# A change to a kernel

A Trainium2 kernel in raw Bass. Each change is traced through the code before it is run; then its result is given, and at the end why.

## The inputs

The reference program's inputs, by name, type and shape:

~~~text
L0_attn_x: float32 [8, 1024, 256]
L0_attn_Wq: float32 [256, 256]
L0_attn_Wk: float32 [256, 256]
L0_attn_Wv: float32 [256, 256]
L0_attn_Wo: float32 [256, 256]
L0_attn_Wa: float32 [256, 16]
L0_attn_ba: float32 [16]
L0_attn_Wb: float32 [256, 16]
L0_attn_bb: float32 [16]
L0_attn_Wgd: float32 [256, 128]
L0_attn_Wgu: float32 [128, 256]
L0_attn_rms_w: float32 [16, 16]
L0_attn_qcw: float32 [256, 4]
L0_attn_qcb: float32 [256]
L0_attn_kcw: float32 [256, 4]
L0_attn_kcb: float32 [256]
L0_attn_vcw: float32 [256, 4]
L0_attn_vcb: float32 [256]
L0_ffn_gate_w: float32 [256, 8]
L0_ffn_w1: float32 [8, 256, 512]
L0_ffn_b1: float32 [8, 512]
L0_ffn_ln1_g: float32 [8, 512]
L0_ffn_ln1_b: float32 [8, 512]
L0_ffn_w2: float32 [8, 512, 256]
L0_ffn_b2: float32 [8, 256]
L0_ffn_ln_g: float32 [256]
L0_ffn_ln_b: float32 [256]
~~~

## The kernel

This version passes the check below. Parts that the changes do not touch are left out, as marked.

~~~python
from contextlib import ExitStack
import concourse.bass as bass
from concourse import mybir
F32 = mybir.dt.float32
F16 = mybir.dt.float16
I32 = mybir.dt.int32
ALU = mybir.AluOpType
ACT = mybir.ActivationFunctionType
AX = mybir.AxisListType.X
P = 128
B, T, D = 8, 1024, 256
H, DH = 16, 16
E, HID = 8, 512
TB = 128
NB = T // TB
KC = D // P
MC = HID // P
TAPS = 4
HALO = TAPS - 1
GRP = 3 * KC
HB = B // 2
HT = HB * TB
NG = NB * B
NTOK = NG * P
ROWS = 512
TILES = 2 * NTOK // ROWS + E - 1
SLOTS = TILES * ROWS
XW = D + 1
BIG = 32768.0
RING = 4
FRING = 8
UNITS = 2 * GRP + 2 + 2 + 4
STORED = UNITS - 2
CH = 4
NCH = TB // CH
PAIRS = CH * (CH - 1) // 2
PAIRD = PAIRS + CH
QG = 4
NQ = NCH // QG
POOL_TAPS = 3
# ... lines 41 to 54 stand in the diff
NORM_MIN = 1e-12
MAGIC = float(0x5F3759DF)
def bass_delta_moe(nc, x, wqkv, cw, wab, wgd, wgu, wo, gate, w1, w2, b2, rows, cols, out):
    ctx = ExitStack()
    with ctx:
        def sb(name, shape, dt=F32):
            return ctx.enter_context(nc.sbuf_tensor(name, shape, dt))
        def ps(name, shape, dt=F32):
            return ctx.enter_context(nc.psum_tensor(name, shape, dt))
        def sem(name):
            return ctx.enter_context(nc.semaphore(name))
        def dram(name, shape, dt=F32):
            return nc.dram_tensor(name, shape, dt, kind="Internal").ap()
        qkv_dram = dram("qkv_scratch", (NB, 3, B, H * DH, TB))
        ab_dram = dram("ab_scratch", (NB, 2, B, H, TB))
        o_dram = dram("o_scratch", (NB, B, H * DH, TB))
        gate_dram = dram("gate_scratch", (NB, KC, P, B * TB))
        xn_dram = dram("xn_scratch", (NG, P, D))
        xh_dram = dram("xh_scratch", (NG, P, D))
        xs_dram = dram("xs_scratch", (SLOTS, XW))
        ys_dram = dram("ys_scratch", (SLOTS, D))
        ecol_dram = dram("ecol_scratch", (E, P, 2 * MC))
        b1_dram = dram("b1_scratch", (E, HID))
        brow_dram = dram("brow_scratch", (E, 2, HID + D), F16)
        w1_dram = dram("w1_scratch", (E, P, 2 * KC * HID), F16)
        ident = sb("ident", [P, P])
        ident16 = sb("ident16", [P, P], F16)
        tri = sb("tri", [P, P])
        ones = sb("ones", [P, P])
        ones16 = sb("ones16", [2, P], F16)
        below = sb("below", [P, E, E])
        minus_half = sb("minus_half", [P, 1])
        thr = sb("thr", [P, NTOK // ROWS])
        kio = sb("kio", [P, TILES])
        WPW = KC * TAPS * 3 * D
        wp_flat = sb("wp", [P, 2 * WPW], F16)
        wp_hi = wp_flat[:, 0:WPW].rearrange("p (k t c) -> p k t c", k=KC, t=TAPS)
        wp_lo = wp_flat[:, WPW:2 * WPW].rearrange("p (k t c) -> p k t c", k=KC, t=TAPS)
        wab_hi = sb("wab_hi", [P, KC, 2 * H], F16)
        wab_lo = sb("wab_lo", [P, KC, 2 * H], F16)
        wgd_hi = sb("wgd_hi", [P, KC, P], F16)
        wgd_lo = sb("wgd_lo", [P, KC, P], F16)
        wgu_sb = sb("wgu_sb", [P, D])
        wo_sb = sb("wo_sb", [P, KC, D])
        gate_sb = sb("gate_sb", [P, KC, E])
        gate_hi = sb("gate_hi", [P, KC, E], F16)
        gate_lo = sb("gate_lo", [P, KC, E], F16)
# ... lines 102 to 116 left out
        rowpair = row_flat[:, :].rearrange("p (r a w) -> p r a w", r=RING, a=2)
# ... lines 118 to 127 left out
        logits = sb("logits", [P, NG, E])
# ... lines 129 to 133 left out
        shifted = og_parts[:, 0, :].rearrange("p (g e) -> p g e", e=E)
        expd = og_parts[:, 1, :].rearrange("p (g e) -> p g e", e=E)
        tot = og_parts[:, 2, :].rearrange("p (e g) -> p e g", e=E)
        cum = og_parts[:, 3, :].rearrange("p (e g) -> p e g", e=E)
        sel = sb("sel", [P, NG, E])
        comb = sb("comb", [P, NG, E])
        lmax = sb("lmax", [P, NG])
        csum = sb("csum", [P, NG])
        n_e = sb("n_e", [P, E])
# ... lines 143 to 145 left out
        seg = expd.rearrange("p g e -> p (g e)").rearrange("p (e g) -> p e g", e=E)
        cmp_k = logits[:, :, :].rearrange("p g e -> p (g e)")
        etile_f = sb("etile_f", [P, TILES])
        etile = sb("etile", [P, TILES], I32)
        posf = sb("posf", [P, 2, NG])
        posi = sb("posi", [P, 2, NG], I32)
        wsel = sb("wsel", [P, 2, NG])
# ... lines 153 to 175 left out
        delta = sb("delta", [P, DH * DH])
        HG = NG // 4
        cmp_flat = og_parts[:, 2:4, :].rearrange("p a c -> p (a c)").bitcast(F16)
        cmp_gt = cmp_flat[:, 0:HG * E * E].rearrange("p (b e f) -> p b e f", b=HG, e=E)
        cmp_eq = cmp_flat[:, HG * E * E:2 * HG * E * E].rearrange("p (b e f) -> p b e f", b=HG, e=E)
# ... lines 181 to 214 left out
        names = """w_in w1_raw0 w1_raw1 w1_raw2 w1_raw3 w1_ctr_done w1_split w1_out0 w1_out1 ecol_out const_ready wsplit tap_split setup_done tables_done
        b1_ps b1_ready b1_out b1_in brow_split brow_out zero_out dsetup
        x_in0 x_in1 x_in2 x_in3 xn_out0 xn_out1 xn_out2 xn_out3 xh_out0 xh_out1 xh_out2 xh_out3
        xsum xneg xctr xsq xstat xpow xn_ready xhi_ready xlo_ready halo_done tr_full tr_free lg_full lg_free
        u_full u_free gd_ready stage_out0 stage_out1 stage_out2 stage_out3
        heads_in heads_free prepared chain pq_full q_full q_free o_ready o_out
        gmax gexp dgate sel_ready pre_full ddisp pos_ready et_ready
        pair_in0 pair_in1 pair_in2 pair_in3 pair_w scat0 scat1 scat2 scat3
# ... lines 223 to 229 left out
        pair_in_s, scat_s, fx_in_s, ga_s = ring("pair_in"), ring("scat"), ring("fx_in", FRING), ring("ga", FRING)
# ... lines 231 to 235 left out
        N_STORE = NB * STORED
# ... lines 237 to 261 left out
        def _(sp):
# ... lines 263 to 289 left out
            def row_step(n):
                sl = n % RING
                sp.wait_ge(s["xn_ready"], n + 1)
                if n + RING < NG:
# ... lines 294 to 347 left out
            for tau in range(NB):
                for w in range(UNITS):
                    unit_store(tau, w)
                    if tau + 1 < NB and 2 <= w < 2 + B:
# ... lines 352 to 357 left out
                    if tau in (1, 2):
                        k0 = ((tau - 1) * UNITS + w)
                        if k0 == 0:
                            sp.wait_ge(s["tables_done"], 1)
                        if k0 < TILES:
                            sp.dma_start(xs_dram.rearrange("(k c p) w -> k p c w", c=MC, p=P)[k0],
                                         zeros[:, :].rearrange("p (o w) -> p o w", o=1).broadcast_to([P, MC, XW])).then_inc(s["zero_out"], 16)
# ... lines 365 to 370 left out
            sp.wait_ge(s["zero_out"], TILES * 16)
            for sl in range(RING):
                sp.wait_ge(xh_out_s[sl], NG // RING * 16)
                sp.wait_ge(xn_out_s[sl], NG // RING * 16)
            def pair_load(g):
                sl = g % RING
                if g >= RING:
                    sp.wait_ge(scat_s[sl], g // RING * 32)
                for a in range(2):
                    sp.dma_start(rowpair[:, sl, a, 0:D], xh_dram[g]).then_inc(pair_in_s[sl], 16)
            for g in range(NG):
                pair_load(g)
                if g == NG // 2:
                    store_o(1)
                if g == NG - 8:
# ... lines 386 to 390 left out
            sp.wait_ge(s["u_full"], NB * UNITS)
            sp.wait_ge(s["et_ready"], 1)
            for sl in range(RING):
                sp.wait_ge(scat_s[sl], NG // RING * 32)
# ... lines 395 to 422 left out
            for k in range(TILES):
                if k + 2 < TILES:
                    load_rows(k + 2)
                store_y(2 * k)
                if k + 2 < TILES:
# ... lines 428 to 465 left out
            for r in range(2):
                sp.wait_ge(y_out_s[r], TILES * 16)
# ... lines 468 to 474 left out
            for g in range(NG):
                if g + FRING < NG:
# ... lines 477 to 481 left out
                if g % B == HB and g // B + 1 < NB - 1:
                    oT_load(g // B + 1)
                if g % B == 2 and 2 <= g // B + 1 < NB:
                    og_load(g // B + 1)
                if g == G_STORE5:
                    store_o(5)
                if g == G_HEADS7:
                    load_heads(7)
                if g == G_STORE6:
# ... lines 491 to 493 left out
            store_o(NB - 1)
            oT_load(NB - 1)
            for g in range(KEPT, NG):
                out_store(g)
            for sl in range(RING):
                sp.wait_ge(out_s[sl], NG // RING * 16)
        @block.tensor
        def _(pe):
# ... lines 502 to 521 left out
            def unit(tau, w):
# ... lines 523 to 526 left out
                if w < 2 * GRP:
                    g, half = w // 2, w % 2
                    o3 = o_.rearrange("p (b t) -> p b t", b=HB)
                    for n in range(KC * TAPS):
                        k, tap = n // TAPS, n % TAPS
                        r = slice(half * HB, (half + 1) * HB)
# ... lines 533 to 565 left out
            for tau in range(NB):
                pe.wait_ge(s["tr_free"], (tau + 1) * B)
                pe.wait_ge(s["halo_done"], tau + 1)
                pe.wait_ge(s["lg_free"], tau)
# ... lines 570 to 576 left out
                for w in range(UNITS):
                    unit(tau, w)
                    queries(Q_UNITS.get(tau * UNITS + w, 0))
                    if tau + 1 < NB and 2 <= w < 2 + B:
                        transposes((tau + 1) * B + w - 2)
            queries(2 * NQ)
            pe.wait_ge(s["sel_ready"], 1)
            pe.wait_ge(s["u_free"], NB * UNITS)
            pe.wait_ge(s["lg_free"], NB)
            sel_flat = sel[:, :, :].rearrange("p g e -> p (g e)")
            nc.tensor.matmul(h_ps[:, 0, :], tri[:, :], sel_flat, start=True, stop=True)
            nc.tensor.matmul(y_ps[:, :, :].rearrange("p a b -> p (a b)"), ones[:, :], sel_flat, start=True, stop=True).then_inc(s["pre_full"], 1)
            def rows_in(k, j):
                sl = k % 2
                pe.wait_ge(xe_in_s[sl], 16 * (k // 2 + 1))
                if k == 0 and j == 0:
                    pe.wait_ge(s["tr_free"], NG)
# ... lines 594 to 600 left out
            def hidden(u):
                k, hf = u // 2, u % 2
                sl = k % 2
                if hf == 0:
                    pe.wait_ge(s["x_ev"], 2 * k + 2)
                    pe.wait_ge(w1_e_s[sl], 32 * (k // 2 + 1))
                for c in range(2):
                    if u >= 1:
                        pe.wait_ge(s["t_done"], 2 * (u - 1) + c + 1)
                    r = slice((2 * hf + c) * P, (2 * hf + c + 1) * P)
# ... lines 611 to 640 left out
            queries(Q_SCATTER)
# ... lines 642 to 644 left out
            for u in range(2 * TILES):
                turn(u)
                if u + 1 < 2 * TILES:
                    hidden(u + 1)
                if u % 2 == 0 and u // 2 + 1 < TILES:
                    rows_in(u // 2 + 1, 0)
                expert_out(u)
                queries(Q_HALVES.get(u, 0))
                if u % 2 == 0 and u // 2 + 1 < TILES:
                    rows_in(u // 2 + 1, 1)
            pe.wait_ge(s["y_ev"], 4 * TILES)
            pe.wait_ge(s["tables_done"], 1)
            for n in range(NG):
# ... lines 658 to 665 left out
                queries(Q_LAST.get(n, 0))
        @block.scalar
        def _(act):
            A = nc.scalar.activation
            act.wait_ge(s["const_ready"], N_CONST)
            act.wait_ge(s["w_in"], N_IN * 16)
            def stats(n):
# ... lines 673 to 676 left out
                A(junk[:, :], x_in[:, sl, :], ACT.Identity, accum_out=stat[:, sl, 0:1]).then_inc(s["xsum"], 1)
                act.wait_ge(s["xsum"], n + 1)
                A(stat[:, sl, 1:2], stat[:, sl, 0:1], ACT.Copy, scale=-1.0 / D).then_inc(s["xneg"], 1)
                act.wait_ge(s["xneg"], n + 1)
                A(x_in[:, sl, :], x_in[:, sl, :], ACT.Identity, bias=stat[:, sl, 1:2]).then_inc(s["xctr"], 1)
                act.wait_ge(s["xctr"], n + 1)
                A(junk[:, :], x_in[:, sl, :], ACT.Square, accum_out=stat[:, sl, 2:3]).then_inc(s["xsq"], 1)
                act.wait_ge(s["xsq"], n + 1)
                A(stat[:, sl, 3:4], stat[:, sl, 2:3], ACT.Copy, scale=1.0 / D, bias=LN_EPS).then_inc(s["xstat"], 1)
            def norm(n):
# ... lines 687 to 692 left out
                A(xn_row[:, sl, :], x_in[:, sl, :], ACT.Copy, scale=stat[:, sl, 4:5]).then_inc(s["xn_ready"], 1)
                act.wait_ge(s["xn_ready"], n + 1)
                A(xhl[:, sl, 0:D], xn_row[:, sl, :], ACT.Copy).then_inc(s["xhi_ready"], 1)
            def columns(n):
# ... lines 697 to 701 left out
                A(xT[:, tau % 2, :, :, b, HALO:].rearrange("p h k t -> p (h k) t"),
                  xtr_ps[:, :, :, :].rearrange("p h k t -> p (h k) t"), ACT.Copy).then_inc(s["tr_free"], 1)
            def unit(tau, w):
# ... lines 705 to 707 left out
                if 2 * GRP <= w < 2 * GRP + 2:
# ... lines 709 to 711 left out
                    ins = A(gd_sb[:, half, :], o_, ACT.Silu)
                    ins.then_inc(s["u_free"], 1)
                    act.wait_ge(s["u_free"], i + 1)
                    A(stat[:, 0, 5:6], stat[:, 0, 4:5], ACT.Copy).then_inc(s["gd_ready"], 1)
                    return
                st = stage_index(tau, w)
                if st >= RING:
                    act.wait_ge(stage_out_s[st % RING], stage_total(st % RING, st))
                if w < 2 * GRP:
                    A(stage[:, st % RING, :], o_, ACT.Silu, bias=conv_b[:, w // 2:w // 2 + 1]).then_inc(s["u_free"], 1)
                elif w < 2 * GRP + 4:
                    A(stage[0:2 * H, st % RING, :], o_[0:2 * H, :], ACT.Sigmoid, bias=ab_b).then_inc(s["u_free"], 1)
                else:
                    A(stage[:, st % RING, :], o_, ACT.Sigmoid).then_inc(s["u_free"], 1)
            def stage_total(slot, upto):
                n = 0
                for i in range(slot, upto, RING):
                    w = i % STORED
                    n += 32 if 2 * GRP <= w < 2 * GRP + 2 else 16
                return n
            nq = [0]
            def takes(upto):
                while nq[0] < upto:
                    q = nq[0]
                    m = q % NQ
                    act.wait_ge(s["q_full"], q + 1)
                    act.wait_ge(s["chain"], STEPS * QG * (q + 1))
                    A(oj[:, m * QG:(m + 1) * QG, :, :].rearrange("p n j c -> p (n j c)"),
                      q_ps[:, 0:QG * DH * CH], ACT.Copy).then_inc(s["q_free"], 1)
                    nq[0] = q + 1
            for n in range(B + 3):
                if n < B:
                    stats(n)
                if 1 <= n < B + 1:
                    norm(n - 1)
                if n >= 3:
                    columns(n - 3)
            for tau in range(NB):
                act.wait_ge(s["lg_full"], tau + 1)
                A(logits[:, tau * B:(tau + 1) * B, :].rearrange("p b e -> p (b e)"), y_flat_ps[:, 0:B * E], ACT.Copy).then_inc(s["lg_free"], 1)
                for w in range(UNITS):
                    if tau + 1 < NB and 3 <= w < B + 3:
                        columns((tau + 1) * B + w - 3)
                    unit(tau, w)
                    if tau + 1 < NB:
                        nb = (tau + 1) * B
                        if w < B:
                            stats(nb + w)
                        if 1 <= w < B + 1:
# ... lines 761 to 770 stand in the diff
                if k >= 2:
                    act.wait_ge(s["y_ev"], 4 * (k - 1))
                if 0 in js:
                    A(w_slot[:, sl, :], x_e[:, sl, :, D:D + 1].rearrange("p c w -> p (c w)"), ACT.Copy).then_inc(s["wt_done"], 1)
                for j in js:
                    act.wait_ge(s["x_tr"], 2 * k + j + 1)
                    if k >= 2:
                        act.wait_ge(s["h_full"], 4 * (k - 1))
                    A(xt_e[:, sl, j, :, :].rearrange("p h r -> p (h r)"), x_ps[:, :, :].rearrange("p h r -> p (h r)"),
                      ACT.Copy).then_inc(s["x_ev"], 1)
            def squares(u):
                for c in range(2):
                    q = 2 * u + c
                    act.wait_ge(s["h_full"], q + 1)
                    if q >= 8:
                        act.wait_ge(s["r_done"], q - 7)
                    A(junk_e[:, c, :], h_ps[:, c, :], ACT.Square, accum_out=ssq[:, q % 8:q % 8 + 1]).then_inc(s["sq_done"], 1)
                for c in range(2):
                    q = 2 * u + c
                    act.wait_ge(s["r_done"], q + 1)
                    if u >= 1:
                        act.wait_ge(s["t_tr"], 5 * u)
                    A(t_sb[:, c, :], h_ps[:, c, :], ACT.Copy, scale=srstd[:, q % 8:q % 8 + 1]).then_inc(s["t_done"], 1)
            def gelu(u):
                k = u // 2
                sl = k % 2
                if u % 2 == 0:
                    act.wait_ge(w2_e_s[sl], 48 * (k // 2 + 1))
                if u >= 2:
                    act.wait_ge(s["y_full"], 2 * (u - 1))
                for m in range(MC):
                    act.wait_ge(s["t_tr"], 5 * u + (m // 2) * 2 + 3)
                    A(act_sb[:, u % 2, m, :], t_ps[:, m, :], ACT.Gelu, bias=ecol_sb[:, sl, 1, m:m + 1],
                      scale=ecol_sb[:, sl, 0, m:m + 1]).then_inc(s["g_done"], 1)
            def out_ev(u):
                k, hf = u // 2, u % 2
                if u >= 2:
                    act.wait_ge(y_out_s[u % 2], 16 * (u // 2))
                for c in range(2):
                    act.wait_ge(s["y_full"], 2 * u + 2)
                    A(y_sb[:, u % 2, c, :], y_ps[:, c, :], ACT.Copy, scale=w_slot[:, k % 2, 2 * hf + c:2 * hf + c + 1]).then_inc(s["y_ev"], 1)
            act.wait_ge(s["zero_out"], TILES * 16)
            act.wait_ge(s["brow_out"], 16)
            act.wait_ge(s["ecol_out"], 16)
            for r in range(2):
                act.wait_ge(w1_out_s[r], 16 * E // 2)
            act.wait_ge(s["pos_ready"], 1)
            for sl in range(RING):
                act.wait_ge(stage_out_s[sl], stage_total(sl, NB * STORED))
            takes(Q_SCATTER)
            rows_ev(0, (0, 1))
            squares(0)
            for u in range(2 * TILES):
                gelu(u)
                if u + 1 < 2 * TILES:
                    squares(u + 1)
                out_ev(u)
                if u % 2 == 0 and u // 2 + 1 < TILES:
                    rows_ev(u // 2 + 1, (0,))
                takes(Q_HALVES.get(u, 0))
                if u % 2 == 0 and u // 2 + 1 < TILES:
                    rows_ev(u // 2 + 1, (1,))
            def fstats(g):
# ... lines 834 to 836 left out
                A(junk[:, :], f_in(g), ACT.Identity, accum_out=st[:, 0:1]).then_inc(s["fsum"], 1)
                act.wait_ge(s["fsum"], g + 1)
                A(st[:, 1:2], st[:, 0:1], ACT.Copy, scale=-1.0 / D).then_inc(s["fneg"], 1)
                act.wait_ge(s["fneg"], g + 1)
                A(f_in(g), f_in(g), ACT.Identity, bias=st[:, 1:2]).then_inc(s["fctr"], 1)
                act.wait_ge(s["fctr"], g + 1)
                A(junk[:, :], f_in(g), ACT.Square, accum_out=st[:, 2:3]).then_inc(s["fsum2"], 1)
                act.wait_ge(s["fsum2"], g + 1)
                A(st[:, 3:4], st[:, 2:3], ACT.Copy, scale=1.0 / D, bias=LN_EPS).then_inc(s["fvar"], 1)
            def fscale(g):
                sl = g % RING
                act.wait_ge(s["frstd"], g + 1)
                A(f_in(g), f_in(g), ACT.Copy, scale=fstat[:, sl, 4:5]).then_inc(s["z_norm"], 1)
            def fsilu(g):
# ... lines 851 to 853 left out
                A(z_of(g), f_in(g), ACT.Silu).then_inc(s["z_silu"], 1)
            def attention_ev(n):
# ... lines 856 to 858 left out
                A(s_sb[:, n % RING, :], so_ps[n % 2], ACT.Copy).then_inc(s["s_free"], 1)
            for i in range(NG + 2):
                if i < NG:
                    fstats(i)
                if 1 <= i < NG + 1:
# ... lines 864 to 868 left out
                takes(Q_TILES.get(i, 0))
            takes(NB * NQ)
            for n in range(KEPT, NG):
                attention_ev(n)
        @block.gpsimd
        def _(pool):
            G = nc.gpsimd
            G.memset(ident[:, :], 0.0).then_inc(s["const_ready"], 1)
            G.memset(tri[:, :], 1.0).then_inc(s["const_ready"], 1)
            G.memset(below[:, :, :], 1.0).then_inc(s["const_ready"], 1)
            pool.wait_ge(s["const_ready"], 3)
            G.affine_select(out=ident[:, :], in_=ident[:, :], compare_op=ALU.not_equal, fill=1.0, base=0,
                            pattern=[[-1, P]], channel_multiplier=1).then_inc(s["const_ready"], 1)
            G.affine_select(out=tri[:, :], in_=tri[:, :], compare_op=ALU.is_gt, fill=0.0, base=0,
                            pattern=[[1, P]], channel_multiplier=-1).then_inc(s["const_ready"], 1)
            G.affine_select(out=below[:, :, :], in_=below[:, :, :], compare_op=ALU.is_gt, fill=0.0, base=0,
                            pattern=[[1, E], [-1, E]], channel_multiplier=0).then_inc(s["const_ready"], 1)
            G.memset(ones[:, :], 1.0).then_inc(s["const_ready"], 1)
            G.memset(ones16[:, :], 1.0).then_inc(s["const_ready"], 1)
            G.memset(minus_half[:, :], -0.5).then_inc(s["const_ready"], 1)
            pool.wait_ge(s["const_ready"], 4)
            G.tensor_copy(ident16[:, :], ident[:, :]).then_inc(s["const_ready"], 1)
            pool.wait_ge(s["w_in"], N_IN * 16)
            n = 0
            def split(hi, lo, full):
                nonlocal n
                G.tensor_copy(hi, full).then_inc(s["wsplit"], 1)
                pool.wait_ge(s["wsplit"], n + 1)
                G.tensor_tensor(lo, full, hi, ALU.subtract).then_inc(s["wsplit"], 1)
                n += 2
            def halo(tau):
# ... lines 900 to 904 left out
                G.tensor_copy(xT[:, par, :, :, :, 0:HALO].rearrange("p h k b t -> p (h k b) t"),
                              xT[:, 1 - par, :, :, :, TB:].rearrange("p h k b t -> p (h k b) t")).then_inc(s["halo_done"], 1)
            def rstd_of(n):
                sl = n % RING
                pool.wait_ge(s["xstat"], n + 1)
                G.tensor_tensor(stat[:, sl, 4:5], stat[:, sl, 3:4], minus_half[:, 0:1], ALU.pow).then_inc(s["xpow"], 1)
            def low(n):
                sl = n % RING
                pool.wait_ge(s["xhi_ready"], n + 1)
                G.tensor_tensor(xhl[:, sl, D:2 * D], xn_row[:, sl, :], xhl[:, sl, 0:D], ALU.subtract).then_inc(s["xlo_ready"], 1)
            G.memset(xT[:, 1, :, :, :, TB:], 0.0).then_inc(s["wsplit"], 1)
# ... lines 916 to 918 left out
            def rest_of_setup(i):
                nonlocal n
                if i < POOL_TAPS:
                    pool.wait_ge(s["wsplit"], n)
                    G.tensor_tensor(wtap, wqkv_raw[:, 0, :], taps_b[:, i, :], ALU.mult).then_inc(s["wsplit"], 1)
                    n += 1
                    pool.wait_ge(s["wsplit"], n)
                    split(wp_hi[:, 0, i, :], wp_lo[:, 0, i, :], wtap)
                elif i == POOL_TAPS:
                    split(gate_hi[:, :, :], gate_lo[:, :, :], gate_sb[:, :, :])
                    split(wab_hi[:, :, :], wab_lo[:, :, :], wab_raw)
                elif i == POOL_TAPS + 1:
                    split(wgd_hi[:, :, :], wgd_lo[:, :, :], wgd_raw)
                    pool.wait_ge(s["wsplit"], n)
                    G.memset(nsq[:, 0, 0:1], 0.0).then_inc(s["setup_done"], 1)
            def tables():
                nonlocal n
                G.memset(zeros[:, :], 0.0).then_inc(s["wsplit"], 1)
                n += 1
                for g in range(KC):
                    G.tensor_scalar(wo_sb[:, g, :], wo_sb[:, g, :], rms_col[:, g:g + 1], None, ALU.mult).then_inc(s["wsplit"], 1)
                    n += 1
                for k in range(TILES):
                    G.memset(kio[:, k:k + 1], float(k)).then_inc(s["wsplit"], 1)
                    n += 1
                for k in range(NTOK // ROWS):
                    G.memset(thr[:, k:k + 1], float(ROWS * k)).then_inc(s["wsplit"], 1)
                    n += 1
                pool.wait_ge(s["wsplit"], n)
                G.memset(nsq[:, 0, 1:2], 0.0).then_inc(s["tables_done"], 1)
            for tau in range(NB):
                for b in range(B + 1):
                    if tau == 0:
                        rest_of_setup(b)
                    if b < B:
                        rstd_of(tau * B + b)
                    if b >= 1:
                        low(tau * B + b - 1)
                if tau == 0:
                    tables()
                if tau + 1 < NB:
                    halo(tau + 1)
                if tau == 0:
                    pool.wait_ge(s["b1_in"], 32)
                    G.tensor_copy(brow16[:, 0, :], brow32).then_inc(s["brow_split"], 1)
                    pool.wait_ge(s["brow_split"], 1)
                    G.tensor_tensor(brow16[:, 1, :], brow32, brow16[:, 0, :], ALU.subtract).then_inc(s["brow_split"], 1)
            pool.wait_ge(s["pos_ready"], 1)
            pool.wait_ge(s["zero_out"], TILES * 16)
            for g in range(NG):
                sl = g % RING
# ... lines 970 to 978 stand in the diff
            for q in range(4 * TILES):
                c = slice(q % 8, q % 8 + 1)
                pool.wait_ge(s["sq_done"], q + 1)
                if q >= 8:
                    pool.wait_ge(s["t_done"], q - 7)
                G.tensor_scalar(svar[:, c], ssq[:, c], 1.0 / HID, LN_EPS, ALU.mult, ALU.add).then_inc(s["var_done"], 1)
                pool.wait_ge(s["var_done"], q + 1)
                G.tensor_tensor(srstd[:, c], svar[:, c], minus_half[:, 0:1], ALU.pow).then_inc(s["r_done"], 1)
            for q in range(2):
                pool.wait_ge(y_out_s[q], TILES * 16)
            def gather(g, a):
                sl = g % FRING
                if a == 0:
                    pool.wait_ge(fx_in_s[sl], 16 * (g // FRING + 1))
                else:
                    pool.wait_ge(ga_s[sl], 32 * (g // FRING) + 16)
                G.indirect_dma_start(f_in(g), None, ys_dram, bass.IndirectOffsetOnAxis(posi[:, a, g:g + 1], 0),
                                     compute_op=ALU.add).then_inc(ga_s[sl], 16)
            def frstd(g):
                sl = g % RING
                pool.wait_ge(s["fvar"], g + 1)
                G.tensor_tensor(fstat[:, sl, 4:5], fstat[:, sl, 3:4], minus_half[:, 0:1], ALU.pow).then_inc(s["frstd"], 1)
            def affine(g):
                sl = g % RING
                pool.wait_ge(s["z_norm"], g + 1)
                G.tensor_tensor(f_in(g), f_in(g), rows_sb[:, 0, :], ALU.mult).then_inc(s["fmul"], 1)
                pool.wait_ge(s["fmul"], g + 1)
                G.tensor_tensor(f_in(g), f_in(g), rows_sb[:, 1, :], ALU.add).then_inc(s["z_ready"], 1)
            def gated(tau, half):
                pool.wait_ge(s[f"og_in{tau % 2}"], 16 * (tau // 2 + 1))
                pool.wait_ge(s["oT_in"], 32 * (tau + 1))
                r = slice(half * HT, (half + 1) * HT)
                G.tensor_tensor(og[:, tau % 2, :, r], og[:, tau % 2, :, r],
                                oT_v[:, :, half * HB:(half + 1) * HB, :].rearrange("p g b t -> p g (b t)"), ALU.mult).then_inc(s["og_done"], 1)
            def product(n):
                pool.wait_ge(s["z_silu"], n + 1)
                pool.wait_ge(s["s_free"], n + 1)
                G.tensor_tensor(z_of(n), z_of(n), s_sb[:, n % RING, :], ALU.mult).then_inc(s["a_mul"], 1)
                pool.wait_ge(s["a_mul"], n + 1)
                if n < KEPT:
                    pool.wait_ge(ax_in_s[n % RING], 16 * (n // RING + 1))
                else:
                    pool.wait_ge(fx_in_s[n % FRING], 16 * (NG // FRING + 1))
                G.tensor_tensor(z_of(n), z_of(n), residual_of(n), ALU.add).then_inc(s["res_done"], 1)
            for g in range(5):
                gather(g, 0)
# ... lines 1025 to 1028 left out
            for i in range(NG + 1):
                if i < NG:
                    frstd(i)
                if 4 <= i + 3 < NG:
# ... lines 1033 to 1035 left out
                if 5 <= i + 4 < NG:
# ... lines 1037 to 1041 left out
            for half in range(2):
                gated(NB - 1, half)
            for n in range(KEPT, NG):
                product(n)
        @block.vector
        def _(dve):
            V = nc.vector
            d = [0]
            def setup(ins):
                ins.then_inc(s["dsetup"], 1)
                d[0] += 1
                dve.wait_ge(s["dsetup"], d[0])
            dve.wait_ge(s["w_in"], N_IN * 16)
            dve.wait_ge(s["b1_ps"], 1)
            setup(V.tensor_reduce(b1_mean[:, :], y_flat_ps[:, 0:E * MC].rearrange("p (e m) -> p e m", m=MC), AX, ALU.add))
            setup(V.tensor_scalar(b1_mean[:, :], b1_mean[:, :], 1.0 / HID, None, ALU.mult))
            V.tensor_tensor(b1_ctr[:, :, :], b1_col,
                            b1_mean[:, :].rearrange("p (e o) -> p e o", o=1).broadcast_to([P, E, MC]),
                            ALU.subtract).then_inc(s["b1_ready"], 1)
            taps = [(0, i) for i in range(POOL_TAPS, TAPS)] + [(1, i) for i in range(TAPS)]
            for q, (k, tap) in enumerate(taps):
                setup(V.tensor_tensor(wtap_v, wqkv_raw[:, k, :], taps_b[:, tap, :], ALU.mult))
                setup(V.tensor_copy(wp_hi[:, k, tap, :], wtap_v))
                V.tensor_tensor(wp_lo[:, k, tap, :], wtap_v, wp_hi[:, k, tap, :], ALU.subtract).then_inc(s["tap_split"], 1)
                dve.wait_ge(s["tap_split"], q + 1)
            V.memset(nsq[:, 1, 0:1], 0.0).then_inc(s["setup_done"], 1)
            for e in range(E):
                if e >= 2:
                    dve.wait_ge(w1_out_s[e % 2], e // 2 * 16)
                for k in range(KC):
                    c = e * KC + k
                    r = (e % 2) * KC + k
                    dve.wait_ge(w1_raw_s[r], (e // 2 + 1) * 16)
                    setup(V.tensor_reduce(w_mean[:, c:c + 1], w1_raw[:, r, :], AX, ALU.add))
                    setup(V.tensor_scalar(w_mean[:, c:c + 1], w_mean[:, c:c + 1], 1.0 / HID, None, ALU.mult))
                    V.tensor_scalar(w1_ctr, w1_raw[:, r, :], w_mean[:, c:c + 1], None, ALU.subtract).then_inc(s["w1_ctr_done"], 1)
                    dve.wait_ge(s["w1_ctr_done"], c + 1)
                    setup(V.tensor_copy(w1_parts[:, e % 2, 0, k, :], w1_ctr))
                    if k == KC - 1:
                        V.tensor_tensor(w1_parts[:, e % 2, 1, k, :], w1_ctr, w1_parts[:, e % 2, 0, k, :], ALU.subtract).then_inc(s["w1_split"], 1)
                        dve.wait_ge(s["w1_split"], e + 1)
                    else:
                        setup(V.tensor_tensor(w1_parts[:, e % 2, 1, k, :], w1_ctr, w1_parts[:, e % 2, 0, k, :], ALU.subtract))
            setup(V.memset(state, 0.0))
            dve.wait_ge(s["setup_done"], 2)
            dve.wait_ge(s["const_ready"], N_CONST)
            for r in range(2):
                dve.wait_ge(w1_out_s[r], 16 * E // 2)
            dve.wait_ge(s["brow_out"], 16)
            gn = [0]
            def go(ins):
                ins.then_inc(s["dgate"], 1)
                gn[0] += 1
                dve.wait_ge(s["dgate"], gn[0])
            def last_of(ap, n):
# ... lines 1097 to 1106 stand in the diff
                other = sh.rearrange("p b (o f) -> p b o f", o=1).broadcast_to(full)
                own = last_of(sh, E)
                go(V.tensor_tensor(cmp_gt, other, own, ALU.is_gt))
                go(V.tensor_tensor(cmp_eq, other, own, ALU.is_equal))
                go(V.tensor_tensor(cmp_eq, cmp_eq, below[:, :, :].rearrange("p (o e) f -> p o e f", o=1).broadcast_to(full), ALU.mult))
# ... lines 1112 to 1126 stand in the diff
                go(V.tensor_copy(tot[:, :, :], y_ps[:, :, :].rearrange("p a (g e) -> p e (a g)", e=E)))
                go(V.tensor_tensor_scan(flat(cum[:, :, :]), flat(seg[:, :, :]), flat(tot[:, :, :]), 0.0, ALU.mult, ALU.add))
                go(V.tensor_copy(n_e[:, :], cum[:, :, NG - 1:NG].rearrange("p e o -> p (e o)")))
                go(V.tensor_tensor(cum[:, :, :], cum[:, :, :], tot[:, :, :], ALU.subtract))
                NT = NTOK // ROWS
                c1 = cmp_k[:, 0:E * NT].rearrange("p (e k) -> p e k", k=NT)
                go(V.tensor_tensor(c1, last_of(n_e[:, :], NT), thr[:, :].rearrange("p (o k) -> p o k", o=1).broadcast_to([P, E, NT]), ALU.is_gt))
                go(V.tensor_reduce(nt_e[:, :], c1, AX, ALU.add))
                c2 = cmp_k[:, E * NT:E * NT + E * E].rearrange("p (e f) -> p e f", f=E)
                go(V.tensor_tensor(c2, below[:, :, :], nt_e[:, :].rearrange("p (o f) -> p o f", o=1).broadcast_to([P, E, E]), ALU.mult))
                go(V.tensor_reduce(bt_e[:, :], c2, AX, ALU.add))
                go(V.tensor_tensor(end_e[:, :], bt_e[:, :], nt_e[:, :], ALU.add))
                c3 = cmp_k[:, E * NT + E * E:E * NT + E * E + TILES * E].rearrange("p (k e) -> p k e", e=E)
                go(V.tensor_tensor(c3, last_of(kio[:, :], E), end_e[:, :].rearrange("p (o e) -> p o e", o=1).broadcast_to([P, TILES, E]), ALU.is_ge))
                go(V.tensor_reduce(etile_f[:, :], c3, AX, ALU.add))
                go(V.tensor_scalar(etile_f[:, :], etile_f[:, :], float(E - 1), None, ALU.min))
                V.tensor_copy(etile[:, :], etile_f[:, :]).then_inc(s["et_ready"], 1)
                go(V.tensor_scalar(bt_e[:, :], bt_e[:, :], float(ROWS), None, ALU.mult))
                go(V.tensor_tensor(cum[:, :, :], cum[:, :, :], last_of(bt_e[:, :], NG), ALU.add))
                pos = shifted
                go(V.tensor_tensor(pos[:, :, :], h_ps[:, 0, :].rearrange("p (g e) -> p g e", e=E), cum[:, :, :].rearrange("p e g -> p g e"), ALU.add))
                hit = expd
                for a in range(2):
                    off, op, back = ((-BIG, ALU.min, BIG), (1.0, ALU.max, -1.0))[a]
                    go(V.scalar_tensor_tensor(out=flat(hit[:, :, :]), in0=flat(pos[:, :, :]), scalar=off, in1=flat(sel[:, :, :]), op0=ALU.add, op1=ALU.mult))
                    go(V.tensor_reduce(posf[:, a, :], hit[:, :, :], AX, op))
                    go(V.tensor_scalar(posf[:, a, :], posf[:, a, :], back, None, ALU.add))
                    go(V.tensor_tensor(hit[:, :, :], pos[:, :, :], last_of(posf[:, a, :], E), ALU.is_equal))
                    go(V.tensor_tensor(hit[:, :, :], hit[:, :, :], comb[:, :, :], ALU.mult))
                    go(V.tensor_reduce(wsel[:, a, :], hit[:, :, :], AX, ALU.add))
                V.tensor_copy(posi[:, :, :], posf[:, :, :]).then_inc(s["pos_ready"], 1)
            pn = [0]
            def pre(ins):
                ins.then_inc(s["prepared"], 1)
                pn[0] += 1
                return pn[0]
            def pre_done(k_):
                dve.wait_ge(s["prepared"], k_)
            def sum_rows(buf, rows_, cols_, out_):
                r = rows_
                while r > 1:
                    r //= 2
                    lo = buf[:, 0:r * cols_]
                    k_ = pre(V.tensor_tensor(out_ if r == 1 else lo, lo, buf[:, r * cols_:2 * r * cols_], ALU.add))
                    pre_done(k_)
            def newton(r_, sq_, x_):
                pre_done(pre(V.tensor_scalar(r_.bitcast(I32), x_.bitcast(I32), -0.5, MAGIC, ALU.mult, ALU.add)))
# ... lines 1174 to 1180 left out
            def prepare(tau):
# ... lines 1182 to 1240 left out
                V.tensor_copy(delta[:, 0:1], delta[:, 0:1]).then_inc(s["heads_free"], 1)
# ... lines 1242 to 1267 left out
            dl = [half(delta[:, :], h).rearrange("p (j i) -> p j i", j=HJ) for h in range(2)]
# ... lines 1269 to 1295 left out
            def q_prod(tau, n):
# ... lines 1297 to 1302 left out
                V.tensor_tensor(dst, last_of(state.rearrange("p j i -> p i j"), CH),
# ... lines 1304 to 1319 left out
                    second_half(n - 1, 1)
                u_of(n, 0)
                if n > 0:
                    second_half(n - 1, 2)
                ku_prod(n, 0)
                q_prod(tau, n)
                w_prod(n, 1)
                ku_sum(n, 0)
                w_sum(n, 1)
                next_state(n, 0)
                u_of(n, 1)
            def finish(tau):
                for part in range(3):
                    second_half(NCH - 1, part)
                chain_done(cn[0])
                acc = wu_flat[:, 0:DH * TB].rearrange("p (n j c) -> p n j c", n=NCH, j=DH)
                at = 0
                for gap in range(CH):
                    w_ = CH - gap
                    part = wu_flat[:, DH * TB:DH * TB + NCH * DH * w_].rearrange("p (n j c) -> p n j c", n=NCH, j=DH)
                    pre_done(pre(V.tensor_tensor(part if gap else acc, uj[:, :, :, 0:w_], bc_mid(m_ts[:, :, at:at + w_], DH), ALU.mult)))
                    if gap:
                        pre_done(pre(V.tensor_tensor(acc[:, :, :, gap:CH], acc[:, :, :, gap:CH], part, ALU.add)))
                    at += w_
                dve.wait_ge(s["q_free"], (tau + 1) * NQ)
                pre_done(pre(V.tensor_tensor(oj, oj, acc, ALU.add)))
                sq = wu_flat[:, DH * TB:2 * DH * TB].rearrange("p (n j c) -> p n j c", n=NCH, j=DH)
                pre_done(pre(V.tensor_tensor(sq, oj, oj, ALU.mult)))
                r = DH
                ms = norm2[:, 0, :]
                while r > 1:
                    r //= 2
                    o_ = ms.rearrange("p (n o c) -> p n o c", o=1, c=CH) if r == 1 else sq[:, :, 0:r, :]
                    pre_done(pre(V.tensor_tensor(o_, sq[:, :, 0:r, :], sq[:, :, r:2 * r, :], ALU.add)))
                pre_done(pre(V.tensor_scalar(ms, ms, 1.0 / DH, RMS_EPS, ALU.mult, ALU.add)))
                newton(rinv[:, 0, :], nsq[:, 0, :], ms)
                if tau > 0:
                    dve.wait_ge(s["o_out"], tau * 16)
                V.tensor_tensor(o_out[:, :, :].rearrange("p j (n c) -> p n j c", c=CH), oj,
                                bc_mid(rinv[:, 0, :].rearrange("p (n c) -> p n c", c=CH), DH), ALU.mult).then_inc(s["o_ready"], 1)
                dve.wait_ge(s["o_ready"], tau + 1)
            setup(V.memset(fm[:, :, 0:CH], 1.0))
            setup(V.memset(sk[:, :, CH - 1:CH], 1.0))
            setup(V.memset(delta[:, 0:1], 0.0))
            for tau in range(NB):
                prepare(tau)
                for n in range(NCH):
# ... lines 1367 to 1376 stand in the diff
    import concourse.bacc as bacc
    from concourse.bass_utils import run_bass_kernel_spmd
    a = {k[3:]: np.asarray(v) for k, v in inputs.items()}
    f = {k[5:] if k.startswith("attn_") else k[4:] + "_f": v for k, v in a.items()}
    def by_partition(v, chunks):
        return v.reshape(chunks, P).T
    ab = np.zeros((P, 1), np.float32)
    ab[0:H, 0], ab[H:2 * H, 0] = f["ba"], f["bb"]
    cols = np.concatenate(
        [by_partition(f[n], KC) for n in ("qcb", "kcb", "vcb")] + [ab, by_partition(f["rms_w"].reshape(-1), KC)]
        + [by_partition(f[n][e], MC) for e in range(E) for n in ("ln1_g_f", "ln1_b_f", "b1_f")], axis=1)
    arrays = {
        "x": f["x"],
        "wqkv": np.concatenate([f["Wq"], f["Wk"], f["Wv"]], axis=1),
        "cw": np.concatenate([f["qcw"], f["kcw"], f["vcw"]], axis=0).T,
        "wab": np.concatenate([f["Wa"], f["Wb"]], axis=1),
        "wgd": f["Wgd"], "wgu": f["Wgu"], "wo": f["Wo"], "gate": f["gate_w_f"],
        "w1": f["w1_f"], "w2": f["w2_f"], "b2": f["b2_f"],
        "rows": np.stack([f["ln_g_f"], f["ln_b_f"]]),
        "cols": cols,
    }
    nc = bacc.Bacc("TRN2", target_bir_lowering=False, num_devices=1)
    maps, args = {}, []
    for name, v in arrays.items():
        v = np.ascontiguousarray(v)
        maps[f"in_{name}"] = v
        args.append(nc.dram_tensor(f"in_{name}", v.shape, mybir.dt.from_np(v.dtype), kind="ExternalInput").ap())
    out = nc.dram_tensor("out_0", f["x"].shape, F32, kind="ExternalOutput").ap()
    bass_delta_moe(nc, *args, out)
    r = run_bass_kernel_spmd(nc, [maps], core_ids=[0])
    return r.results[0]["out_0"]
~~~

## The check

Each version is built for the chip and then run in the instruction-level simulator with its race detector on. The run must end, and the outputs must be finite and agree with the reference within bounds. A version can fail by a data race, a semaphore race, a deadlock, NaN or inf, wrong values, a read of memory that it has not written, or a refusal by the build. The simulator fills memory that was never written with NaN and refuses most reads of bytes that still belong to an earlier tile.

## Change 1, to the kernel above

~~~diff
--- before.py
+++ after.py
@@ -41,14 +41,15 @@
 QRING = 2
 STEPS = 12
 Q_UNITS = {50: 1, 59: 2, 63: 3, 67: 4, 71: 5, 81: 6, 85: 7, 88: 8, 123: 9, 127: 10, 131: 11, 140: 12, 144: 13, 148: 14, 154: 15}
-Q_SCATTER = 22
-Q_HALVES = {2: 23, 3: 24, 15: 25, 17: 26, 19: 27, 21: 28, 23: 29, 25: 30, 27: 31, 28: 32, 40: 33, 42: 34, 44: 35, 46: 36, 48: 37,
-     49: 38, 51: 39, 53: 40, 65: 41, 67: 42, 68: 43, 70: 44, 72: 45, 74: 46, 76: 47}
-Q_LAST = {0: 48, 10: 49, 13: 50, 15: 51, 18: 52, 21: 53, 23: 54, 26: 55, 29: 56, 41: 57, 43: 58, 46: 59, 49: 60, 51: 61, 54: 62,
-     55: 64}
-Q_TILES = {1: 48, 13: 49, 16: 50, 18: 51, 21: 52, 24: 53, 26: 54, 29: 55, 32: 56, 44: 57, 46: 58, 49: 59, 52: 60, 54: 61, 57: 62,
-     59: 63, 62: 64}
-G_STORE5, G_HEADS7, G_STORE6 = 3, 10, 34
+Q_SCATTER = 20
+Q_ROWS = {35: 17, 45: 18, 55: 19}
+Q_HALVES = {2: 21, 4: 22, 6: 23, 7: 24, 19: 25, 21: 26, 23: 27, 25: 28, 27: 29, 28: 30, 30: 31, 32: 32, 44: 33, 46: 34, 47: 35, 49:
+     36, 51: 37, 53: 38, 55: 39, 57: 40, 68: 41, 70: 42, 72: 43, 74: 44, 76: 45}
+Q_LAST = {0: 46, 1: 47, 3: 48, 15: 49, 18: 50, 21: 51, 23: 52, 26: 53, 29: 54, 31: 55, 34: 56, 46: 57, 48: 58, 51: 59, 54: 60, 55:
+     64}
+Q_TILES = {1: 46, 4: 47, 6: 48, 18: 49, 21: 50, 24: 51, 26: 52, 29: 53, 32: 54, 34: 55, 37: 56, 49: 57, 51: 58, 54: 59, 57: 60, 59:
+     61, 62: 62, 65: 63}
+G_STORE5, G_HEADS7, G_STORE6 = 8, 15, 39
 KEPT = NG - B
 LN_EPS = 1e-5
 RMS_EPS = 1e-6
@@ -761,10 +762,16 @@
                             norm(nb + w - 1)
                     takes(Q_UNITS.get(tau * UNITS + w, 0))
             takes(2 * NQ)
-            for hf in range(4):
-                act.wait_ge(s["gmax"], hf + 1)
-                r = slice(hf * HG, (hf + 1) * HG)
-                A(expd[:, r, :].rearrange("p b e -> p (b e)"), shifted[:, r, :].rearrange("p b e -> p (b e)"), ACT.Exp).then_inc(s["gexp"], 1)
+            act.wait_ge(s["gmax"], 4)
+            A(expd[:, :, :].rearrange("p b e -> p (b e)"), shifted[:, :, :].rearrange("p b e -> p (b e)"), ACT.Exp).then_inc(s["gexp"], 1)
+            act.wait_ge(s["pos_ready"], 1)
+            act.wait_ge(s["zero_out"], TILES * 16)
+            for g in range(NG):
+                sl = g % RING
+                if g >= RING:
+                    act.wait_ge(scat_s[sl], g // RING * 32)
+                A(rowpair[:, sl, :, D:D + 1].rearrange("p a o -> p (a o)"), wsel[:, :, g:g + 1].rearrange("p a o -> p (a o)"), ACT.Copy).then_inc(s["pair_w"], 1)
+                takes(Q_ROWS.get(g, 0))
             def rows_ev(k, js):
                 sl = k % 2
                 act.wait_ge(xe_in_s[sl], 16 * (k // 2 + 1))
@@ -970,9 +977,7 @@
                 if g >= RING:
                     pool.wait_ge(scat_s[sl], g // RING * 32)
                 pool.wait_ge(pair_in_s[sl], 32 * (g // RING + 1))
-                for a in range(2):
-                    G.tensor_copy(rowpair[:, sl, a, D:D + 1], wsel[:, a, g:g + 1]).then_inc(s["pair_w"], 1)
-                pool.wait_ge(s["pair_w"], 2 * g + 2)
+                pool.wait_ge(s["pair_w"], g + 1)
                 for a in range(2):
                     G.indirect_dma_start(xs_dram, bass.IndirectOffsetOnAxis(posi[:, a, g:g + 1], 0), rowpair[:, sl, a, :],
                                          None).then_inc(scat_s[sl], 16)
@@ -1097,10 +1102,10 @@
                 shape = list(ap.shape) + [n]
                 return ap.rearrange("p a (b o) -> p a b o", o=1).broadcast_to(shape) if len(ap.shape) == 3 else \
                     ap.rearrange("p (a o) -> p a o", o=1).broadcast_to(shape)
-            def gating(hf):
+            def choose(hf):
                 r = slice(hf * HG, (hf + 1) * HG)
                 full = [P, HG, E, E]
-                sh, sl_, ex, cs = shifted[:, r, :], sel[:, r, :], expd[:, r, :], csum[:, r]
+                sh, sl_ = shifted[:, r, :], sel[:, r, :]
                 go(V.tensor_reduce(lmax[:, r], logits[:, r, :], AX, ALU.max))
                 V.tensor_tensor(sh, logits[:, r, :], last_of(lmax[:, r], E), ALU.subtract).then_inc(s["gmax"], 1)
                 dve.wait_ge(s["gmax"], hf + 1)
@@ -1112,15 +1117,16 @@
                 go(V.tensor_tensor(cmp_gt, cmp_gt, cmp_eq, ALU.add))
                 go(V.tensor_reduce(sl_, cmp_gt, AX, ALU.add))
                 go(V.tensor_scalar(sl_, sl_, 1.5, None, ALU.is_lt))
-                dve.wait_ge(s["gexp"], hf + 1)
-                go(V.tensor_tensor(ex, sl_, ex, ALU.mult))
+            def weigh():
+                ex, cs = expd[:, :, :], csum[:, :]
+                dve.wait_ge(s["gexp"], 1)
+                go(V.tensor_tensor(ex, sel[:, :, :], ex, ALU.mult))
                 go(V.tensor_reduce(cs, ex, AX, ALU.add))
                 go(V.reciprocal(cs, cs))
-                go(V.tensor_tensor(comb[:, r, :], ex, last_of(cs, E), ALU.mult))
+                go(V.tensor_tensor(comb[:, :, :], ex, last_of(cs, E), ALU.mult))
             def flat(ap):
                 return ap.rearrange("p a b -> p (a b)")
             def dispatch():
-                V.tensor_copy(csum[:, 0:1], csum[:, 0:1]).then_inc(s["sel_ready"], 1)
                 go(V.memset(seg[:, :, :], 1.0))
                 go(V.memset(seg[:, :, 0:1], 0.0))
                 dve.wait_ge(s["pre_full"], 1)
@@ -1367,10 +1373,15 @@
                     chunk(tau, n)
                 finish(tau)
                 if tau == 1:
+                    dve.wait_ge(s["lg_free"], NB - 2)
+                    dve.wait_ge(s["tables_done"], 1)
+                    for hf in range(3):
+                        choose(hf)
                     dve.wait_ge(s["lg_free"], NB)
-                    dve.wait_ge(s["tables_done"], 1)
-                    for hf in range(4):
-                        gating(hf)
+                    choose(3)
+                    V.tensor_copy(delta[:, 0:1], delta[:, 0:1]).then_inc(s["sel_ready"], 1)
+                    dve.wait_ge(s["sel_ready"], 1)
+                    weigh()
                     dispatch()
 def kernel(**inputs):
     import numpy as np
~~~

### Trace

1. The diff, hunk by hunk.
   - Constants: `Q_SCATTER` goes 22→20, `Q_ROWS` is new, `Q_HALVES`/`Q_LAST`/`Q_TILES` are re-timed, and `G_STORE5, G_HEADS7, G_STORE6` become 8, 15, 39.
   - ACT: four quarter Exps become one over all of `shifted`→`expd` after `gmax` 4. A 64-trip loop copies `wsel[:, :, g]` into `rowpair[:, sl, :, D]`, increments `pair_w`, and calls `takes(Q_ROWS...)`.
   - Pool: the two copies per group go, and the wait becomes `pair_w` ≥ g+1.
   - DVE: `gating` splits into `choose(hf)` and `weigh()`. `sel_ready` moves ahead of `weigh`, carried by a copy of `delta[:, 0:1]`. The first three `choose` calls wait for `lg_free` NB-2.

2. Numbers: NB=8, NG=64, HG=16, NQ=8, UNITS=20, TILES=39, so 78 halves and 64 queries. `Q_UNITS` ends at 15, and `takes(2 * NQ)` gives 16.

3. Does `choose(0..2)` read logits too early? It reads groups 0–47. `lg_free` ≥ 6 covers tau 0–5, which is groups 0–47. `choose(3)` reads 48–63 after `lg_free` 8. That covers the data.

4. Could the earlier start touch shared scratch still used by the unit loop? `finish(1)` waits `q_free` ≥ 16. ACT's unit loop takes at most 15, so the sixteenth increment comes from `takes(2 * NQ)`, after all ACT units. `choose(0)` therefore starts no earlier than before in relation to ACT's work. Closed by `dve.wait_ge(s["q_free"], (tau + 1) * NQ)`.

5. Exp. `gmax` is incremented once per `choose` by the write of `sh`, so 4 means all of `shifted` is written. `choose` uses `logits`, `lmax`, `shifted`, `sel` and the comparison area in og_parts 2:4. It never touches `expd`, which is og_parts 1. `weigh` waits `gexp` 1. `dispatch` then sets `seg`, an alias of `expd`, after `weigh` has waited on every `go`. `pos` overwrites `shifted` after Exp completed. Cycle? ACT waits for `choose(3)`, which lies behind `lg_free`, already issued by ACT, and behind Pool's `tables_done`. No cycle.

6. `sel_ready`. The last write of `sel` is a `go` with its wait, then the delta copy increments. Of what `choose` and `weigh` write, PE reads only `sel`, so it may run beside `weigh`. PE writes `h_ps` bank 0 and `y_ps`, while `weigh` uses SBUF only; DVE reads PSUM after `pre_full`. `cum`/`tot` overwrite the comparison area after `choose` ended on the same queue with waits. The Trainium skill's vector page warns that a same-engine read-after-write needs a semaphore. The delta copy is followed by `dve.wait_ge(s["sel_ready"], 1)`, and `finish` had already done `chain_done`.

7. Shapes. `wsel[:, :, g:g+1]` is [P,2,1] with outer step 64, merged to [P,2]. `rowpair[:, sl, :, D:D+1]` is [P,2,1] with step 257, merged likewise. Merging a unit dimension is the form used by `x_e[:, sl, :, D:D + 1]`. Both are F32 in SBUF and partitions come from dim 0. Legal for ACT.
   `comb`, `csum` and `ex` in `weigh` are [P,64,8] and [P,64]. `last_of(cs, E)` gives [P,64,8]. Legal.

8. Row loop by hand.
   - g=0: ACT writes slot 0 column D after `pos_ready` and `zero_out`, and `pair_w` becomes 1. Pool waits `pair_in` 32 and `pair_w` 1, then issues two scatters.
   - g=4: ACT waits `scat_s[0]` 32, both scatters of g=0, then writes slot 0.
   - g=35: slot 3, `scat` ≥ 256, `pair_w` 36, then takes query 17.
   - g=63: slot 3, `scat` ≥ 480, `pair_w` 64.
   The DMA writes columns 0:D and ACT writes column D, so the bytes are disjoint. The next scatter of a slot needs ACT's own increment, so no later one can fill the count. `wsel` was finished before `pos_ready`.

9. What went with the old order? Pool formerly wrote column D after `pair_in`, which lay behind SP's `xh_out`/`xn_out` waits. ACT now writes slots 0–3 without either. Could `row_flat` share bytes with `xn_row` or `xhl`, whose last stores only SP waits for? Its size is 4·2·257 = 2056 words. `xn_row` plus an F16 `xhl` would be 2048, but so would eight `f_in` rows. The definitions are left out, so the sharing is not shown. This stays an open risk of a data race for g=0..3.

10. Does query 17 at g=35 deadlock? PE has passed the prefix matmuls and is in `queries(20)`. DVE goes on to tau 2 after `pos_ready` without needing ACT's row loop. It does need heads(2). SP can issue pair loads only to g=39 while ACT stands at 35, so heads(2) must not be loaded at g=56. The printed order of the tail is `store_o(5)`, then `load_heads(7)`, then `store_o(6)`, so `store_o(1)` would pair with `load_heads(3)`, leaving heads(2) earlier. The lines at 386–390 are left out; this reading gives no cycle. `store_o(1)` at g=32 needs `o_ready` 2, finished before dispatch.

11. Query totals. After rows ACT has 19, `takes(20)` gives 20, and halves go 21..45 on both engines. PE's tail runs 46..64, reaching 64 at n=55. ACT reaches 48 at i=6, 56 at i=37 and 63 at i=65, inside `range(NG + 2)`, then 64 by `takes(NB * NQ)`. PE standing in queries at n=55 has issued all attention for n<56, and ACT handles n≥56 after the loop.

12. SP tail. `store_o(5)` at g=8 needs query 48, which ACT takes at i=6. `store_o(6)` at g=39 needs 56, taken at i=37. Rows reach g+8 ahead, so ACT reaches both. The distances are those of 3 against 1 and 34 against 32. `load_heads(7)` at 15 follows prepare(6). The stores of o 2..4 in the tile loop are left out. Queries 24, 32 and 40 now fall at u=7, 32 and 57. At u=7 ACT needs tile 4 for `squares(8)`; SP loads rows k+2 first, so a store at k≥2 would not block it. The position itself is not shown.

13. Weighing. No fault follows from printed lines. The riskiest new access is ACT's write of `rowpair` column D for g=0..3. For later groups it is closed by `act.wait_ge(scat_s[sl], g // RING * 32)`, and for the first four it depends on the unseen layout of `row_flat`. Second is a hang from the unseen `store_o` positions. The forecast is a pass, with a data race as the main alternative.

Verdict before the run: it passes the check (chance of passing: 60 in 100).

### Result

The version passed the check. It also gave the right result on a Trainium2 chip.

## Why change 1 passed

A near version read memory that it had not written, or went out of bounds:

~~~text
RuntimeError: Attempt to read data for sbuf tensor n_e (id: 44) accessed memory that's uninitialized
~~~

From that version to this one:

~~~diff
--- before.py
+++ after.py
@@ -1380,5 +1380,5 @@
                     dve.wait_ge(s["lg_free"], NB)
                     choose(3)
-                    V.tensor_copy(n_e[:, 0:1], n_e[:, 0:1]).then_inc(s["sel_ready"], 1)
+                    V.tensor_copy(delta[:, 0:1], delta[:, 0:1]).then_inc(s["sel_ready"], 1)
                     dve.wait_ge(s["sel_ready"], 1)
                     weigh()
~~~

The place most easily broken is the carrier of `sel_ready`. The increment has to come after the last `choose`, and the copy that carries it really reads its operand.

The old line copied `csum[:, 0:1]`, which `gating` had filled by then. In this version `csum` is first written in `weigh()`, after the increment, so the carrier needs another buffer.

`V.tensor_copy(delta[:, 0:1], delta[:, 0:1])` reads bytes set before the tau loop by `setup(V.memset(delta[:, 0:1], 0.0))`, and `prepare` already copies them the same way for `heads_free`. The chain's work on `delta` is behind `chain_done(cn[0])` in `finish`.

The near version copied `n_e[:, 0:1]`. The first printed write of `n_e` is `go(V.tensor_copy(n_e[:, :], cum[:, :, NG - 1:NG]...` in `dispatch()`, which runs later. The message names exactly that tensor as uninitialized. The rule, that such a copy of unwritten bytes is refused even when its value is unused, comes from the message and the check.

The order also holds: each `choose` ends in a `go` wait, so `sel` is complete when the carrier increments `sel_ready`. The simulator run and the chip run both passed.

The trace in hindsight. The forecast was right. Step 6 decided the order: `sel` is complete before the delta copy, and of what `choose` and `weigh` write PE reads only `sel` while `weigh` runs. It noted `chain_done` but never asked who first wrote `delta[:, 0:1]`, nor that `csum` had become unwritten at this point, so the memory risk shown by the near version was left unexamined. 

Step 9 rested on the left-out layout of `row_flat`; the pass shows no race there in the simulator. Step 10's place for the heads(2) load was a guess, and step 12 left the `store_o` positions open; the run ended, so neither hangs in this version.

To carry over. When a semaphore increment carried by a dummy copy is moved earlier, check that the buffer it copies has been written by that new point; the old carrier's buffer may now be filled only later.
